# A change to a kernel

A Trainium2 kernel in raw Bass. Each change is traced through the code before it is run; then its result is given, and at the end why.

## The inputs

From the reference program:

~~~python
kernel_name = 'mk_adaln_ffn_d1_seqx_r2_5ca7ce'
_drawn_inputs = setup_inputs
def setup_inputs(seed: int=0):
    np.random.seed(seed)
    _w = jnp.asarray
    def _rec_inputs():
        import jax
        import jax.numpy as jnp
        _rk = jax.random.key(seed)
        x = -7.109e-05 + 0.9999 * jax.random.normal(jax.random.fold_in(_rk, 1), (32, 128, 2048), jnp.float32)
        _lenS = 128 - jax.random.randint(jax.random.fold_in(_rk, 7), (32,), 0, max(1, 128 // 4) + 1, jnp.int32)
        _lenS2 = 128 - jax.random.randint(jax.random.fold_in(_rk, 8), (32,), 0, max(1, 128 // 4) + 1, jnp.int32)
        itok_B_0_30 = jax.random.randint(jax.random.fold_in(_rk, 11), (32,), 0, 31, jnp.int32)
        return (x, itok_B_0_30)
    x, itok_B_0_30 = _rec_inputs()
    def _L0_cond_setup():
        import jax, jax.numpy as jnp
        import numpy as np
        B, C, D, T, S = (64, 128, 128, 2048, 32)
        key = jax.random.key(seed)
        k1, k2, k3 = jax.random.split(key, 3)
        x = jax.random.normal(k1, (B, C, T), dtype=jnp.float32)
        subjects = jax.random.randint(k2, (B,), 0, S, dtype=jnp.int64)
        weights = jax.random.normal(k3, (S, C, D), dtype=jnp.float32) * (1.0 / np.sqrt(C))
        return {'x': x, 'subjects': subjects, 'weights': weights}
    _L0_cond_all = _L0_cond_setup()
    _L0_cond_in = {k: v for k, v in _L0_cond_all.items() if k in ('weights',)}
    del _L0_cond_all
    def _L0_ffn_setup():
        import jax, jax.numpy as jnp
        import numpy as np
        BATCH, TOK, DIM, OUT = (4, 1024, 2048, 2048)
        E, R, TOP_K = (8, 16, 2)
        SCALING = 16.0 / R
        key = jax.random.key(seed)
        ks = jax.random.split(key, 6)
        return {'x': jax.random.normal(ks[0], (BATCH, TOK, DIM), dtype=jnp.float32), 'W_base': jax.random.normal(ks[1], (OUT, DIM), dtype=jnp.float32) / np.sqrt(DIM), 'b_base': jax.random.normal(ks[2], (OUT,), dtype=jnp.float32) * 0.01, 'W_gate': jax.random.normal(ks[3], (E, DIM), dtype=jnp.float32) * 0.01, 'A': jax.random.normal(ks[4], (E, R, DIM), dtype=jnp.float32) / np.sqrt(DIM), 'B': jax.random.normal(ks[5], (OUT, OUT // OUT * R * 0 + R), dtype=jnp.float32)[None].repeat(E, 0) * 0.0 + jax.random.normal(ks[5], (E, OUT, R), dtype=jnp.float32) * 0.02}
    _L0_ffn_all = _L0_ffn_setup()
    _L0_ffn_in = {k: v for k, v in _L0_ffn_all.items() if k in ('W_base', 'b_base', 'W_gate', 'A', 'B')}
    del _L0_ffn_all
    return {'x': x, 'itok_B_0_30': itok_B_0_30, 'L0_cond_weights': _L0_cond_in['weights'], 'L0_ffn_W_base': _L0_ffn_in['W_base'], 'L0_ffn_b_base': _L0_ffn_in['b_base'], 'L0_ffn_W_gate': _L0_ffn_in['W_gate'], 'L0_ffn_A': _L0_ffn_in['A'], 'L0_ffn_B': _L0_ffn_in['B']}
def setup_inputs(seed=0):
    import zlib
    import numpy as np
    out = dict(_drawn_inputs(seed))
    spreads = {}
    factors = {'L0_ffn_b_base': 8.0}
    for name, (base, spread) in spreads.items():
        noise = np.random.default_rng([zlib.crc32(name.encode()), seed]).standard_normal(out[name].shape)
        drawn = base * np.exp(spread * noise) if base else spread * noise
        out[name] = jnp.asarray(drawn.astype(out[name].dtype))
    for name, factor in factors.items():
        out[name] = (out[name] * factor).astype(out[name].dtype)
    return out
~~~

## The kernel

This version passes the check below. Parts that the changes do not touch are left out, as marked.

~~~python
from contextlib import ExitStack
import concourse.bass as bass
from concourse import mybir
P = 128
NB = 32
T = 2048
O = 2048
KC = T // P
OC = 512
NOC = O // OC
E, R = 8, 16
ER = E * R
HW = ER + E
GK = OC // P
NG = KC // GK
NW = O // P
SCALING = 16.0 / R
TOP = 2.0 ** 14
EXP_MASK = 0x7F800000
TINY = 2.0 ** -60
Y_DOWN = 2.0 ** -22
Y_UNIT = 2.0 ** -6
ALU = mybir.AluOpType
ACT = mybir.ActivationFunctionType
F32 = mybir.dt.float32
BF16 = mybir.dt.bfloat16
F16 = mybir.dt.float16
U32 = mybir.dt.uint32
I32 = mybir.dt.int32
AX_X = mybir.AxisListType.X
RMAX = bass.bass_isa.ReduceOp.max
# ... lines 32 to 44 stand in the diff
            return ctx.enter_context(nc.sbuf_tensor(name, shape, dt))
        def bank(name):
            return ctx.enter_context(nc.psum_tensor(name, [P, OC], F32))
        def sem(name):
            return ctx.enter_context(nc.semaphore(name))
        WT = sb("WT", [P, 2, KC, O], F16)
        AT = sb("AT", [P, 2, KC, HW], F16)
        BT = sb("BT", [P, 2, O], F16)
        inv_w = sb("inv_w", [P, O], BF16)
        inv_ag = sb("inv_ag", [P, HW])
        inv_b = sb("inv_b", [P, ER])
        bias = sb("bias", [P, O])
        X = [sb("x_even", [P, T]), sb("x_odd", [P, T])]
        XP = sb("x_parts", [P, 2, T], F16)
        Y = sb("y_parts", [P, 2, KC, P], F16)
        WC = sb("w_cond", [P, P])
        WCP = sb("w_cond_parts", [P, 2, P], F16)
        spare = sb("spare", [P, T])
        scaled_acc = sb("scaled_acc", [P, OC])
# ... lines 64 to 70 stand in the diff
        idx_sb = sb("idx", [1, NB], I32)
        amax = sb("amax", [P, 2])
        wait_taker = sb("wait_taker", [P, 2])
        amax_all = sb("amax_all", [P, 2])
        clamped = sb("clamped", [P, 2])
        pow2 = sb("pow2", [P, 2])
        rpow2 = sb("rpow2", [P, 2])
        xw_scale = sb("xw_scale", [P, 2])
        y_inv = sb("y_inv", [P, 2])
        row_max = sb("row_max", [P, 1])
# ... lines 81 to 87 stand in the diff
        exp_sum = sb("exp_sum", [P, 1])
        found = sb("found", [P, E])
        first = sb("first", [P, 1])
        pick1 = sb("pick1", [P, E])
        rest = sb("rest", [P, E])
        rest_max = sb("rest_max", [P, 1])
        pick2 = sb("pick2", [P, E])
        picked = sb("picked", [P, E])
        top_p = sb("top_p", [P, E])
        top_sum = sb("top_sum", [P, 1])
        rtop = sb("rtop", [P, 1])
        route = sb("route", [P, E])
        hw_max = sb("hw_max", [P, 1])
        hw_clamped = sb("hw_clamped", [P, 1])
        hw_pow2 = sb("hw_pow2", [P, 1])
        hw_rpow2 = sb("hw_rpow2", [P, 1])
        hw_scale = sb("hw_scale", [P, 1])
        hw_inv = sb("hw_inv", [P, 1])
# ... lines 106 to 111 stand in the diff
        stage = [X[1][:, :], bias[:, :], spare[:, :], xp_f32]
        STAGE_A, STAGE_G, STAGE_B, STAGE_BJ = range(4)
        STAGE_BT = STAGE_B
        idx_in = sem("idx_in")
        x_in = [sem("x_even_in"), sem("x_odd_in")]
        w_in = sem("w_in")
        stage_in = [sem(f"stage{i}_in") for i in range(4)]
        bias_in = sem("bias_in")
        out_done = [sem("out_even_done"), sem("out_odd_done")]
        consts = sem("consts")
        pool_chain = sem("pool_chain")
        amax_ready = sem("amax_ready")
        amax_shared = sem("amax_shared")
        xw_scale_ready = sem("xw_scale_ready")
        xw_hi = sem("xw_hi")
# ... lines 127 to 133 stand in the diff
        small_filled = sem("small_filled")
# ... lines 135 to 140 stand in the diff
        shifted_ready = sem("shifted_ready")
        exps_ready = sem("exps_ready")
        hw_ready = sem("hw_ready")
        hwT_filled = sem("hwT_filled")
        hwT_hi = sem("hwT_hi")
        hwT_ready = sem("hwT_ready")
        acc_done = sem("acc_done")
        acc_read = sem("acc_read")
        finished = sem("finished")
        dve_chain = sem("dve_chain")
        rows_w = w_base.rearrange("(n p) t -> n p t", p=P)
        a_rows = a_lora.rearrange("e r t -> (e r) t")
        b_rows = b_lora.rearrange("e (p j) r -> p e (j r)", p=P)
        bias_row = b_base.rearrange("(a o) -> a o", a=1).to_broadcast([P, O])
# ... lines 155 to 160 stand in the diff
            def load_xw(b, par):
                sp.dma_start(X[par][:, :], x[bass.ds(b, 1)].rearrange("a p t -> p (a t)")).then_inc(x_in[par], 16)
                row = sp.value_load(idx_sb[0:1, bass.ds(b, 1)], min_val=0, max_val=w_cond.shape[0] - 1)
                if not (isinstance(b, int) and b == 0):
                    sp.wait_ge(xw_parts, b)
                sp.dma_start(WC[:, :], w_cond[bass.ds(row, 1)].rearrange("a c d -> c (a d)")).then_inc(w_in, 16)
            def store(b, par):
                for oc in range(NOC):
                    sp.wait_ge(finished, b * NOC + (oc + 1))
                    sp.dma_start(out[bass.ds(b, 1), :, oc * OC:(oc + 1) * OC].rearrange("a p t -> p (a t)"),
                                 X[par][:, oc * OC:(oc + 1) * OC]).then_inc(out_done[par], 16)
            sp.dma_start(idx_sb[:, :], idx.rearrange("(a b) -> a b", a=1)).then_inc(idx_in, 16)
            sp.wait_ge(idx_in, 16)
            load_xw(0, 0)
            sp.dma_start(stage[STAGE_A], a_rows).then_inc(stage_in[STAGE_A], 16)
            sp.dma_start(stage[STAGE_G][0:E, :], w_gate).then_inc(stage_in[STAGE_G], 16)
            sp.dma_start(stage[STAGE_B].rearrange("p (e n) -> p e n", e=E), b_rows).then_inc(stage_in[STAGE_B], 16)
            for r in range(4):
                if r == 0:
                    sp.wait_ge(tr_filled, GROUP_A + NG)
                elif r == 1:
                    sp.wait_ge(small_filled, FILL_GT + 1)
                elif r == 2:
                    sp.wait_ge(bt_parts, 1)
                else:
                    sp.wait_ge(tr_filled, GROUP_B + NG)
                sp.dma_start(stage[r], rows_w[r]).then_inc(stage_in[r], 16)
            with sp.Fori(1, NW // 4) as q:
                for s in range(4):
                    sp.wait_ge(tr_filled, q * (4 * NG) + (GROUP_W + NG * (s - 3)))
                    sp.dma_start(stage[s], rows_w[bass.ds(q * 4 + s, 1)].rearrange("a p t -> p (a t)")
                                 ).then_inc(stage_in[s], 16)
            sp.wait_ge(tr_filled, GROUP_W + NG * (NW - 3))
            load_xw(1, 1)
            sp.wait_ge(tr_filled, GROUP_W + NG * (NW - 2))
# ... lines 196 to 212 left out
        @block.gpsimd
        def _(pool):
            nc.gpsimd.memset(ident[:, :], 0.0).then_inc(pool_chain, 1)
            pool.wait_ge(pool_chain, 1)
            nc.gpsimd.affine_select(out=ident[:, :], in_=ident[:, :], compare_op=ALU.not_equal, fill=1.0, base=0,
                                    pattern=[[-1, P]], channel_multiplier=1).then_inc(consts, 1)
            for e in range(E):
                nc.gpsimd.memset(iota_m8[:, e:e + 1], float(e - E)).then_inc(consts, 1)
            nc.gpsimd.memset(ones[:, :], 1.0).then_inc(consts, 1)
            def share_maxima(b):
                pool.wait_ge(amax_ready, b + 1)
                nc.gpsimd.tensor_tensor(wait_taker[:, :], amax[:, :], ones[:, 0:2], ALU.mult)
                nc.gpsimd.partition_all_reduce(amax_all[:, :], amax[:, :], P, RMAX).then_inc(amax_shared, 1)
            def add_bias(par):
                nc.gpsimd.tensor_tensor(X[par][:, :], X[par][:, :], bias[:, :], ALU.add).then_inc(bias_added, 1)
            pool.wait_ge(consts, E + 2)
            share_maxima(0)
            pool.wait_ge(stage_in[STAGE_B], 16)
            pool.wait_ge(tr_filled, NG)
            nc.gpsimd.tensor_copy(b_columns, b_staged).then_inc(b_reordered, 1)
            share_maxima(1)
            pool.wait_ge(bias_in, 16)
            pool.wait_ge(finished, NOC)
            add_bias(0)
            pool.wait_ge(xw_parts, 2)
            add_bias(1)
            with pool.Fori(0, (NB - 2) // 2) as i:
                for b, par in ((i * 2 + 2, 0), (i * 2 + 3, 1)):
                    share_maxima(b)
                    pool.wait_ge(xw_parts, b + 1)
                    add_bias(par)
        @block.scalar
        def _(act):
            def split_x_hi(b, par):
# ... lines 247 to 261 stand in the diff
            def split_w_hi(r, group):
# ... lines 263 to 270 stand in the diff
            def split_hwT_hi(b):
# ... lines 272 to 318 stand in the diff
            exp_row(NB - 1)
            split_hwT_hi(NB - 1)
        @block.vector
        def _(dve):
            chain = {"base": 0, "n": 0}
            def link(ins):
# ... lines 325 to 333 stand in the diff
                dve.wait_ge(w_in, 16 * (b + 1))
                nc.vector.tensor_reduce(amax[:, 1:2], WC[:, :], AX_X, ALU.max,
# ... lines 336 to 342 stand in the diff
                                                    in1=pow2[:, 1:2], op0=ALU.mult, op1=ALU.mult))
            def split_x_lo(b, par):
                dve.wait_ge(xw_hi, b + 1)
                nc.vector.scalar_tensor_tensor(out=XP[:, 1, :], in0=X[par][:, :], scalar=xw_scale[:, 0:1],
                                               in1=XP[:, 0, :], op0=ALU.mult, op1=ALU.subtract)
                nc.vector.scalar_tensor_tensor(out=WCP[:, 1, :], in0=WC[:, :], scalar=xw_scale[:, 1:2],
                                               in1=WCP[:, 0, :], op0=ALU.mult, op1=ALU.subtract).then_inc(xw_parts, 1)
            def split_lo(hi, dst, dst_hi, src, down=1.0):
# ... lines 351 to 378 stand in the diff
                                                    in1=inv_ag[:, :], op0=ALU.mult, op1=ALU.mult))
                link(nc.vector.tensor_reduce(neg_max[:, :], h[:, ER:HW], AX_X, ALU.max, negate=True))
                nc.vector.tensor_scalar(shifted[:, :], h[:, ER:HW], neg_max[:, :], None,
                                        ALU.add).then_inc(shifted_ready, 1)
                dve.wait_ge(shifted_ready, b + 1)
                link(nc.vector.scalar_tensor_tensor(out=found[:, :], in0=shifted[:, :], scalar=0.0, in1=iota_m8[:, :],
                                                    op0=ALU.is_equal, op1=ALU.mult))
                link(nc.vector.tensor_reduce(first[:, :], found[:, :], AX_X, ALU.min))
                link(nc.vector.tensor_scalar(pick1[:, :], iota_m8[:, :], first[:, :], None, ALU.is_equal))
                link(nc.vector.scalar_tensor_tensor(out=rest[:, :], in0=pick1[:, :], scalar=-1e38, in1=shifted[:, :],
                                                    op0=ALU.mult, op1=ALU.add))
                link(nc.vector.tensor_reduce(rest_max[:, :], rest[:, :], AX_X, ALU.max))
                link(nc.vector.scalar_tensor_tensor(out=found[:, :], in0=rest[:, :], scalar=rest_max[:, :],
                                                    in1=iota_m8[:, :], op0=ALU.is_equal, op1=ALU.mult))
                link(nc.vector.tensor_reduce(first[:, :], found[:, :], AX_X, ALU.min))
                link(nc.vector.tensor_scalar(pick2[:, :], iota_m8[:, :], first[:, :], None, ALU.is_equal))
                link(nc.vector.tensor_tensor(picked[:, :], pick1[:, :], pick2[:, :], ALU.add))
                dve.wait_ge(exps_ready, b + 1)
                link(nc.vector.reciprocal(rtop[:, :], exp_sum[:, :]))
                link(nc.vector.scalar_tensor_tensor(out=top_p[:, :], in0=exps[:, :], scalar=rtop[:, :],
                                                    in1=picked[:, :], op0=ALU.mult, op1=ALU.mult))
                link(nc.vector.tensor_reduce(top_sum[:, :], top_p[:, :], AX_X, ALU.add))
                link(nc.vector.reciprocal(rtop[:, :], top_sum[:, :]))
                link(nc.vector.tensor_scalar(route[:, :], top_p[:, :], rtop[:, :], SCALING, ALU.mult, ALU.mult))
                link(nc.vector.tensor_tensor(hw[:, :, :], h[:, 0:ER].rearrange("p (e r) -> p e r", e=E),
                                             route[:, :].rearrange("p (e a) -> p e a", a=1).to_broadcast([P, E, R]),
                                             ALU.mult))
# ... lines 406 to 412 stand in the diff
            def split_hwT_lo(b):
                dve.wait_ge(hwT_hi, b + 1)
                nc.vector.scalar_tensor_tensor(out=hwT[:, 1, :], in0=small[:, 0:P], scalar=1.0, in1=hwT[:, 0, :],
                                               op0=ALU.mult, op1=ALU.subtract).then_inc(hwT_ready, 1)
            def finish(b, par, oc, half):
                cols = bass.ds(oc * OC, OC)
                if not (isinstance(b, int) and b == 0):
                    dve.wait_ge(finished, b * NOC + oc)
                dve.wait_ge(acc_done, b * NOC + oc + 1)
                nc.vector.scalar_tensor_tensor(out=scaled_acc[:, :], in0=acc[half][:, :], scalar=y_inv[:, par:par + 1],
                                               in1=inv_w[:, cols], op0=ALU.mult, op1=ALU.mult)
                nc.vector.scalar_tensor_tensor(out=X[par][:, cols], in0=delta[half][:, :], scalar=hw_inv[:, :],
                                               in1=X[par][:, cols], op0=ALU.mult, op1=ALU.add).then_inc(acc_read, 1)
                dve.wait_ge(acc_read, b * NOC + oc + 1)
                nc.vector.tensor_tensor(X[par][:, cols], X[par][:, cols], scaled_acc[:, :], ALU.add).then_inc(finished, 1)
# ... lines 428 to 473 stand in the diff
                chain["base"], chain["n"] = q * (4 * per_block) + (start - 4 * per_block), 0
# ... lines 475 to 487 stand in the diff
                split_hwT_lo(b)
                find_x_maxima(b + 1, 1 - par, n)
                scale_x(b + 1, 1 - par)
                split_x_lo(b + 1, 1 - par)
                dve.wait_ge(bias_added, b + 1)
# ... lines 493 to 499 stand in the diff
                for k, (b, par, n) in enumerate(((i * 2 + 1, 1, i + 1), (i * 2 + 2, 0, i + 1))):
                    chain["base"], chain["n"] = i * (2 * per_row) + (start + k * per_row), 0
                    period(b, par, n)
                    assert chain["n"] == per_row, chain["n"]
            chain["base"], chain["n"] = start + (NB - 2) * per_row, 0
            routing(NB - 1, 1)
            split_hwT_lo(NB - 1)
            dve.wait_ge(bias_added, NB)
            for oc in range(NOC):
                finish(NB - 1, 1, oc, oc % 2)
        @block.tensor
        def _(pe):
            def three(dst, lhs, rhs, start, stop):
# ... lines 513 to 529 stand in the diff
                mm.then_inc(h_ready, 1)
            def base_step(oc, half, k):
                cols = bass.ds(oc * OC, OC)
                three(acc[half][:, :], [Y[:, s, k, :] for s in range(2)], [WT[:, s, k, cols] for s in range(2)],
                      k == 0, k == KC - 1)
            def delta_step(oc, half):
                cols = bass.ds(oc * OC, OC)
                three(delta[half][:, :], [hwT[:, s, :] for s in range(2)], [BT[:, s, cols] for s in range(2)],
                      True, True).then_inc(acc_done, 1)
            def transpose_hw(b):
                pe.wait_ge(hw_ready, b + 1)
                nc.tensor.transpose(small[:, 0:P], hw[:, :, :].rearrange("p e r -> p (e r)"),
                                    ident[:, :]).then_inc(hwT_filled, 1)
            def spread_scales(parity, ready, emptied, p=P):
# ... lines 544 to 613 stand in the diff
                        base_step(oc, oc % 2, k)
                        if oc == 1 and k == GK - 1:
                            pe.wait_ge(hwT_ready, b + 1)
                            delta_step(0, 0)
# ... lines 618 to 624 stand in the diff
                        delta_step(oc, oc % 2)
            with pe.Fori(1, NB - 1) as b:
                period(b)
            period(NB - 1, last=True)
_INS = ['x', 'itok_B_0_30', 'L0_cond_weights', 'L0_ffn_W_base', 'L0_ffn_b_base', 'L0_ffn_W_gate', 'L0_ffn_A',
        'L0_ffn_B']
_OUTS = [((NB, P, O), 'float32')]
def kernel(**inputs):
    import numpy as _np
    import concourse.bacc as _bacc
    from concourse import mybir as _mybir
    from concourse.bass_utils import run_bass_kernel_spmd as _run
    nc = _bacc.Bacc("TRN2", target_bir_lowering=False, num_devices=1)
    arrays, args = {}, []
    for name in _INS:
        a = _np.ascontiguousarray(inputs[name])
        arrays[f"in_{name}_dram"] = a
        args.append(nc.dram_tensor(f"in_{name}_dram", a.shape, _mybir.dt.from_np(a.dtype), kind="ExternalInput").ap())
    for i, (shape, dtype) in enumerate(_OUTS):
        dt = _mybir.dt.from_np(_np.dtype(dtype))
        args.append(nc.dram_tensor(f"out_{i}_dram", shape, dt, kind="ExternalOutput").ap())
    adaln_ffn_kernel(nc, *args)
    r = _run(nc, [arrays], core_ids=[0])
    got = tuple(r.results[0][f"out_{i}_dram"] for i in range(len(_OUTS)))
    return got[0]
~~~

## The check

Each version is built for the chip and then run in the instruction-level simulator with its race detector on. The run must end, and the outputs must be finite and agree with the reference within bounds. A version can fail by a data race, a semaphore race, a deadlock, NaN or inf, wrong values, a read of memory that it has not written, or a refusal by the build. The simulator fills memory that was never written with NaN and refuses most reads of bytes that still belong to an earlier tile.

## Change 1, to the kernel above

~~~diff
--- before.py
+++ after.py
@@ -32,13 +32,13 @@
 GROUP_A = NG
 GROUP_B = 2 * NG
 GROUP_W = 3 * NG
-HI_W = 2 * NG
-FILL_A, FILL_G, FILL_GT, FILL_B, FILL_W = range(5)
-ROWS_A, ROWS_G, ROWS_B, ROWS_W = range(4)
+SPLIT_W = 2 * NG
+FILL_A, FILL_G, FILL_GT, FILL_W, FILL_B = range(5)
+ROWS_A, ROWS_G, ROWS_W, ROWS_B = range(4)
 def group_y(b):
     return b * NG + (GROUP_W + NG * NW - NG)
-def hi_y(b):
-    return b * NG + (HI_W + NG * NW - NG)
+def split_y(b):
+    return b * NG + (SPLIT_W + NG * NW - NG)
 def adaln_ffn_kernel(nc, x, idx, w_cond, w_base, b_base, w_gate, a_lora, b_lora, out):
     with ExitStack() as ctx:
         def sb(name, shape, dt=F32):
@@ -64,7 +64,7 @@
         h = sb("h", [P, HW])
         hw = sb("hw", [P, E, R])
         hwT = sb("hwT", [P, 2, P], F16)
-        diag = sb("diag", [P, 2, P])
+        diag = sb("diag", [P, 2, 2, P])
         ident = sb("ident", [P, P])
         ones = sb("ones", [P, P])
         iota_m8 = sb("iota_m8", [P, E])
@@ -81,7 +81,7 @@
         row_clamped = sb("row_clamped", [P, 1])
         row_pow2 = sb("row_pow2", [P, 1])
         row_rpow2 = sb("row_rpow2", [P, 1])
-        row_scale = sb("row_scale", [P, 2])
+        b_scale = sb("b_scale", [P, 1])
         neg_max = sb("neg_max", [P, 1])
         shifted = sb("shifted", [P, E])
         exps = sb("exps", [P, E])
@@ -106,6 +106,7 @@
         acc = [bank("acc0"), bank("acc1")]
         delta = [bank("delta0"), bank("delta1")]
         tr = [bank("tr0"), bank("tr1")]
+        ring = tr + [acc[1], delta[1]]
         h_ps = bank("h_ps")
         small = bank("small")
         xp_f32 = XP[:, :, :].rearrange("p s t -> p (s t)").bitcast(F32)
@@ -127,7 +128,6 @@
         xw_parts = sem("xw_parts")
         bias_added = sem("bias_added")
         rows_scale = sem("rows_scale")
-        rows_scaled = sem("rows_scaled")
         tr_filled = sem("tr_filled")
         tr_hi = sem("tr_hi")
         tr_emptied = sem("tr_emptied")
@@ -135,6 +135,7 @@
         small_hi = sem("small_hi")
         small_emptied = sem("small_emptied")
         b_reordered = sem("b_reordered")
+        bt_copied = sem("bt_copied")
         bt_hi = sem("bt_hi")
         bt_parts = sem("bt_parts")
         h_ready = sem("h_ready")
@@ -155,6 +156,8 @@
         NJ = O // P
         b_staged = stage[STAGE_B].rearrange("p (e j r) -> p e j r", e=E, j=NJ)
         b_columns = stage[STAGE_BJ].rearrange("p (j e r) -> p e j r", e=E, j=NJ)
+        def chunks(banks, j):
+            return banks[j % len(banks)][:, :].rearrange("p (k n) -> p k n", k=GK)
         block = ctx.enter_context(nc.Block())
         @block.sync
         def _(sp):
@@ -247,15 +250,10 @@
                 act.wait_ge(xw_scale_ready, b + 1)
                 nc.scalar.activation(XP[:, 0, :], X[par][:, :], ACT.Copy, scale=xw_scale[:, 0:1])
                 nc.scalar.activation(WCP[:, 0, :], WC[:, :], ACT.Copy, scale=xw_scale[:, 1:2]).then_inc(xw_hi, 1)
-            def split_y_hi(group, hi, j):
+            def split_y_hi(group, banks, j):
                 act.wait_ge(tr_filled, group + j + 1)
-                nc.scalar.activation(Y[:, 0, GK * j:GK * (j + 1), :],
-                                     tr[j % 2][:, :].rearrange("p (k n) -> p k n", k=GK),
+                nc.scalar.activation(Y[:, 0, GK * j:GK * (j + 1), :], chunks(banks, j),
                                      ACT.Copy, scale=Y_DOWN).then_inc(tr_hi, 1)
-            def scale_rows(n, rows):
-                act.wait_ge(rows_scale, n + 1)
-                nc.scalar.activation(rows, rows, ACT.Copy,
-                                     scale=row_scale[0:rows.shape[0], 0:1]).then_inc(rows_scaled, 1)
             def copy_scales(fill, dst):
                 act.wait_ge(small_filled, fill + 1)
                 nc.scalar.copy(dst, small[:, 0:dst.shape[1]]).then_inc(small_emptied, 1)
@@ -263,8 +261,7 @@
                 for j in range(NG):
                     act.wait_ge(tr_filled, group + j + 1)
                     nc.scalar.activation(WT[:, 0, GK * j:GK * (j + 1), bass.ds(r * P, P)],
-                                         tr[j % 2][:, :].rearrange("p (k n) -> p k n", k=GK),
-                                         ACT.Copy).then_inc(tr_hi, 1)
+                                         chunks(ring, j), ACT.Copy).then_inc(tr_hi, 1)
             def exp_row(b):
                 act.wait_ge(shifted_ready, b + 1)
                 nc.scalar.activation(exps[:, :], shifted[:, :], ACT.Exp, accum_out=exp_sum[:, :]).then_inc(exps_ready, 1)
@@ -272,47 +269,45 @@
                 act.wait_ge(hwT_filled, b + 1)
                 nc.scalar.activation(hwT[:, 0, :], small[:, 0:P], ACT.Copy).then_inc(hwT_hi, 1)
             split_x_hi(0, 0)
-            scale_rows(ROWS_A, stage[STAGE_A])
-            for j in range(NG):
-                split_y_hi(0, 0, j)
-            scale_rows(ROWS_G, stage[STAGE_G][0:E, :])
+            for j in range(NG):
+                split_y_hi(0, ring, j)
             copy_scales(FILL_A, inv_ag[:, 0:ER])
             for j in range(NG):
                 act.wait_ge(tr_filled, GROUP_A + j + 1)
-                nc.scalar.activation(AT[:, 0, GK * j:GK * (j + 1), 0:ER],
-                                     tr[j % 2][:, :].rearrange("p (k n) -> p k n", k=GK), ACT.Copy).then_inc(tr_hi, 1)
+                nc.scalar.activation(AT[:, 0, GK * j:GK * (j + 1), 0:ER], chunks(ring, j), ACT.Copy).then_inc(tr_hi, 1)
             copy_scales(FILL_G, inv_ag[:, ER:HW])
             act.wait_ge(small_filled, FILL_GT + 1)
             nc.scalar.activation(AT[:, 0, :, ER:HW], small[:, 0:KC * E].rearrange("p (k e) -> p k e", k=KC),
                                  ACT.Copy).then_inc(small_hi, 1)
+            bt_cols = stage[STAGE_BT].rearrange("q (p j) -> q j p", j=NJ)
+            for j in range(NG):
+                act.wait_ge(tr_filled, GROUP_B + j + 1)
+                nc.scalar.copy(bt_cols[:, GK * j:GK * (j + 1), :], chunks(ring, j)).then_inc(bt_copied, 1)
+            copy_scales(FILL_W, inv_w[:, 0:P])
+            split_w_hi(0, GROUP_W)
             act.wait_ge(rows_scale, ROWS_B + 1)
-            nc.scalar.activation(BT[:, 0, :], stage[STAGE_BT], ACT.Copy, scale=row_scale[:, 0:1]).then_inc(bt_hi, 1)
+            nc.scalar.activation(BT[:, 0, :], stage[STAGE_BT], ACT.Copy, scale=b_scale[:, 0:1]).then_inc(bt_hi, 1)
             copy_scales(FILL_B, inv_b[:, :])
             exp_row(0)
-            scale_rows(ROWS_W, stage[0])
-            copy_scales(FILL_W, inv_w[:, 0:P])
             for r in range(1, 4):
-                scale_rows(ROWS_W + r, stage[r])
-                split_w_hi(r - 1, GROUP_W + NG * (r - 1))
-                if r == 1:
+                if r == 2:
                     split_hwT_hi(0)
-                copy_scales(FILL_W + r, inv_w[:, r * P:(r + 1) * P])
+                copy_scales(FILL_W + 1 + r, inv_w[:, r * P:(r + 1) * P])
+                split_w_hi(r, GROUP_W + NG * r)
             with act.Fori(1, NW // 4) as q:
                 for s in range(4):
                     r = q * 4 + s
-                    scale_rows(r + ROWS_W, stage[s])
-                    split_w_hi(r - 1, r * NG + (GROUP_W - NG))
-                    copy_scales(r + FILL_W, inv_w[:, bass.ds(r * P, P)])
-            split_w_hi(NW - 1, GROUP_W + NG * (NW - 1))
+                    copy_scales(r + (FILL_W + 1), inv_w[:, bass.ds(r * P, P)])
+                    split_w_hi(r, r * NG + GROUP_W)
             split_x_hi(1, 1)
             for j in range(NG):
-                split_y_hi(group_y(1), hi_y(1), j)
+                split_y_hi(group_y(1), tr, j)
             def period(b, par):
                 exp_row(b)
                 split_hwT_hi(b)
                 split_x_hi(b + 1, 1 - par)
                 for j in range(NG):
-                    split_y_hi(group_y(b + 1), hi_y(b + 1), j)
+                    split_y_hi(group_y(b + 1), tr, j)
             with act.Fori(0, (NB - 2) // 2) as i:
                 period(i * 2 + 1, 1)
                 period(i * 2 + 2, 0)
@@ -325,9 +320,9 @@
                 chain["n"] += 1
                 ins.then_inc(dve_chain, 1)
                 dve.wait_ge(dve_chain, chain["base"] + chain["n"])
-            def power_of_two(dst, top, src, mask_in):
-                link(nc.vector.tensor_scalar(mask_in, src, TINY, None, ALU.max))
-                link(nc.vector.tensor_scalar(dst.bitcast(U32), mask_in.bitcast(U32), EXP_MASK, None, ALU.bitwise_and))
+            def power_of_two(dst, src, clamped):
+                link(nc.vector.tensor_scalar(clamped, src, TINY, None, ALU.max))
+                link(nc.vector.tensor_scalar(dst.bitcast(U32), clamped.bitcast(U32), EXP_MASK, None, ALU.bitwise_and))
             def find_x_maxima(b, par, n):
                 dve.wait_ge(x_in[par], 16 * (n + 1))
                 nc.vector.tensor_reduce(amax[:, 0:1], X[par][:, :], AX_X, ALU.max, apply_absolute_value=True)
@@ -336,7 +331,7 @@
                                         apply_absolute_value=True).then_inc(amax_ready, 1)
             def scale_x(b, par):
                 dve.wait_ge(amax_shared, b + 1)
-                power_of_two(pow2[:, :], TOP, amax_all[:, :], clamped[:, :])
+                power_of_two(pow2[:, :], amax_all[:, :], clamped[:, :])
                 link(nc.vector.reciprocal(rpow2[:, :], pow2[:, :]))
                 nc.vector.tensor_scalar(xw_scale[:, :], rpow2[:, :], TOP, None, ALU.mult).then_inc(xw_scale_ready, 1)
                 link(nc.vector.scalar_tensor_tensor(out=y_inv[:, par:par + 1], in0=pow2[:, 0:1], scalar=Y_UNIT,
@@ -351,28 +346,27 @@
                 dve.wait_ge(tr_hi, hi + 1)
                 nc.vector.scalar_tensor_tensor(out=dst, in0=src, scalar=down, in1=dst_hi,
                                                op0=ALU.mult, op1=ALU.subtract).then_inc(tr_emptied, 1)
-            def bank_chunks(j):
-                return tr[j % 2][:, :].rearrange("p (k n) -> p k n", k=GK)
-            def split_y_lo(hi, j):
+            def split_y_lo(hi, banks, j):
                 ks = slice(GK * j, GK * (j + 1))
-                split_lo(hi + j, Y[:, 1, ks, :], Y[:, 0, ks, :], bank_chunks(j), Y_DOWN)
+                split_lo(hi + j, Y[:, 1, ks, :], Y[:, 0, ks, :], chunks(banks, j), Y_DOWN)
             def split_w_lo(r, hi):
                 for j in range(NG):
                     ks = slice(GK * j, GK * (j + 1))
-                    split_lo(hi + j, WT[:, 1, ks, bass.ds(r * P, P)], WT[:, 0, ks, bass.ds(r * P, P)], bank_chunks(j))
-            def scale_of_rows(rows, parity, diag_used, scaled):
+                    split_lo(hi + j, WT[:, 1, ks, bass.ds(r * P, P)], WT[:, 0, ks, bass.ds(r * P, P)], chunks(ring, j))
+            def scale_of_rows(rows, parity, before, scale_dst=None):
                 p = rows.shape[0]
                 link(nc.vector.tensor_reduce(row_max[0:p, :], rows, AX_X, ALU.max, apply_absolute_value=True))
-                power_of_two(row_pow2[0:p, :], TOP, row_max[0:p, :], row_clamped[0:p, :])
+                power_of_two(row_pow2[0:p, :], row_max[0:p, :], row_clamped[0:p, :])
                 link(nc.vector.reciprocal(row_rpow2[0:p, :], row_pow2[0:p, :]))
-                if diag_used is not None:
-                    dve.wait_ge(small_filled, diag_used)
-                nc.vector.tensor_scalar(diag[0:p, parity, :], ident[0:p, :], row_pow2[0:p, :], 1.0 / TOP,
-                                        ALU.mult, ALU.mult)
-                if scaled is not None:
-                    dve.wait_ge(rows_scaled, scaled)
-                nc.vector.tensor_scalar(row_scale[0:p, 0:1], row_rpow2[0:p, :], TOP, None,
-                                        ALU.mult).then_inc(rows_scale, 1)
+                for used, count in before:
+                    dve.wait_ge(used, count)
+                if scale_dst is None:
+                    nc.vector.tensor_scalar(diag[0:p, parity, 0, :], ident[0:p, :], row_rpow2[0:p, :], TOP,
+                                            ALU.mult, ALU.mult)
+                else:
+                    nc.vector.tensor_scalar(scale_dst, row_rpow2[0:p, :], TOP, None, ALU.mult)
+                nc.vector.tensor_scalar(diag[0:p, parity, 1, :], ident[0:p, :], row_pow2[0:p, :], 1.0 / TOP,
+                                        ALU.mult, ALU.mult).then_inc(rows_scale, 1)
             def routing(b, par):
                 dve.wait_ge(h_ready, b + 1)
                 link(nc.vector.scalar_tensor_tensor(out=h[:, :], in0=h_ps[:, 0:HW], scalar=y_inv[:, par:par + 1],
@@ -406,7 +400,7 @@
                 hw_flat = hw[:, :, :].rearrange("p e r -> p (e r)")
                 link(nc.vector.tensor_tensor(hw_flat, hw_flat, inv_b[:, :], ALU.mult))
                 link(nc.vector.tensor_reduce(hw_max[:, :], hw_flat, AX_X, ALU.max, apply_absolute_value=True))
-                power_of_two(hw_pow2[:, :], TOP, hw_max[:, :], hw_clamped[:, :])
+                power_of_two(hw_pow2[:, :], hw_max[:, :], hw_clamped[:, :])
                 link(nc.vector.reciprocal(hw_rpow2[:, :], hw_pow2[:, :]))
                 nc.vector.tensor_scalar(hw_inv[:, :], hw_pow2[:, :], 1.0 / TOP, None, ALU.mult)
                 nc.vector.tensor_scalar(hw_flat, hw_flat, hw_rpow2[:, :], TOP, ALU.mult, ALU.mult).then_inc(hw_ready, 1)
@@ -428,46 +422,47 @@
             find_x_maxima(0, 0, 0)
             dve.wait_ge(consts, E + 2)
             dve.wait_ge(stage_in[STAGE_A], 16)
-            scale_of_rows(stage[STAGE_A], ROWS_A % 2, None, None)
+            scale_of_rows(stage[STAGE_A], 0, [])
             scale_x(0, 0)
             split_x_lo(0, 0)
             dve.wait_ge(stage_in[STAGE_G], 16)
-            scale_of_rows(stage[STAGE_G][0:E, :], ROWS_G % 2, None, 1)
-            for j in range(NG):
-                split_y_lo(0, j)
+            scale_of_rows(stage[STAGE_G][0:E, :], 1, [])
+            for j in range(NG):
+                split_y_lo(0, ring, j)
             for j in range(NG):
                 ks = slice(GK * j, GK * (j + 1))
-                split_lo(NG + j, AT[:, 1, ks, 0:ER], AT[:, 0, ks, 0:ER], bank_chunks(j))
+                split_lo(NG + j, AT[:, 1, ks, 0:ER], AT[:, 0, ks, 0:ER], chunks(ring, j))
             dve.wait_ge(small_hi, 1)
             nc.vector.scalar_tensor_tensor(out=AT[:, 1, :, ER:HW],
                                            in0=small[:, 0:KC * E].rearrange("p (k e) -> p k e", k=KC), scalar=1.0,
                                            in1=AT[:, 0, :, ER:HW], op0=ALU.mult,
                                            op1=ALU.subtract).then_inc(small_emptied, 1)
-            bt_cols = stage[STAGE_BT].rearrange("q (p j) -> q j p", j=NJ)
-            for j in range(NG):
-                dve.wait_ge(tr_filled, GROUP_B + j + 1)
-                nc.vector.tensor_copy(bt_cols[:, GK * j:GK * (j + 1), :], bank_chunks(j)).then_inc(tr_emptied, 1)
-            dve.wait_ge(tr_emptied, GROUP_B + NG)
-            scale_of_rows(stage[STAGE_BT], ROWS_B % 2, FILL_A + 1, 2)
+            dve.wait_ge(stage_in[0], 32)
+            scale_of_rows(stage[0], 0, [(tr_filled, GROUP_A + NG)])
+            dve.wait_ge(bt_copied, NG)
+            scale_of_rows(stage[STAGE_BT], 1, [(small_filled, FILL_GT + 1)], b_scale[:, :])
+            split_w_lo(0, SPLIT_W)
+            dve.wait_ge(stage_in[1], 32)
+            scale_of_rows(stage[1], 0, [(tr_filled, GROUP_W + NG)])
             dve.wait_ge(bt_hi, 1)
-            nc.vector.scalar_tensor_tensor(out=BT[:, 1, :], in0=stage[STAGE_BT], scalar=row_scale[:, 0:1],
+            nc.vector.scalar_tensor_tensor(out=BT[:, 1, :], in0=stage[STAGE_BT], scalar=b_scale[:, :],
                                            in1=BT[:, 0, :], op0=ALU.mult, op1=ALU.subtract).then_inc(bt_parts, 1)
             dve.wait_ge(small_emptied, FILL_B + 1)
             routing(0, 0)
-            for r in range(4):
-                dve.wait_ge(stage_in[r], 16 * (2 if r < 3 else 1))
-                scale_of_rows(stage[r], (ROWS_W + r) % 2, [FILL_G + 1, FILL_B + 1, FILL_W + 1, FILL_W + 2][r], 2 + r)
-                if r > 0:
-                    split_w_lo(r - 1, HI_W + NG * (r - 1))
-                if r == 1:
-                    split_hwT_lo(0)
+            split_w_lo(1, SPLIT_W + NG)
+            dve.wait_ge(stage_in[2], 32)
+            scale_of_rows(stage[2], 1, [(small_filled, FILL_B + 1)])
+            split_hwT_lo(0)
+            dve.wait_ge(stage_in[3], 16)
+            scale_of_rows(stage[3], 0, [(tr_filled, GROUP_W + NG * 2)])
+            split_w_lo(2, SPLIT_W + NG * 2)
             def w_blocks(q):
                 for s in range(4):
                     r = q * 4 + s
                     dve.wait_ge(stage_in[s], (q + (2 if s < 3 else 1)) * 16)
-                    scale_of_rows(stage[s], (ROWS_W + s) % 2, r + (FILL_W - 1), r + 2)
-                    split_w_lo(r - 1, r * NG + (HI_W - NG))
-                dve.wait_ge(small_emptied, q * 4 + FILL_W)
+                    scale_of_rows(stage[s], (s + 1) % 2, [(tr_filled, r * NG + (GROUP_W - NG))])
+                    split_w_lo(r - 1, r * NG + (SPLIT_W - NG))
+                dve.wait_ge(small_emptied, q * 4 + (FILL_W + 1))
                 finish(0, 0, q - 1, 0)
             start, per_block = chain["n"], 4
             with dve.Fori(1, NW // 4) as q:
@@ -475,13 +470,13 @@
                 w_blocks(q)
                 assert chain["n"] == 4 * per_block
             chain["base"], chain["n"] = start + (NW - 4) * per_block, 0
-            split_w_lo(NW - 1, HI_W + NG * (NW - 1))
-            dve.wait_ge(small_emptied, FILL_W + NW)
+            split_w_lo(NW - 1, SPLIT_W + NG * (NW - 1))
+            dve.wait_ge(small_emptied, FILL_W + 1 + NW)
             find_x_maxima(1, 1, 0)
             scale_x(1, 1)
             split_x_lo(1, 1)
             for j in range(NG):
-                split_y_lo(hi_y(1), j)
+                split_y_lo(split_y(1), tr, j)
             finish(0, 0, NOC - 1, 1)
             def period(b, par, n):
                 routing(b, par)
@@ -493,7 +488,7 @@
                 for oc in range(NOC - 1):
                     finish(b, par, oc, oc % 2)
                 for j in range(NG):
-                    split_y_lo(hi_y(b + 1), j)
+                    split_y_lo(split_y(b + 1), tr, j)
                 finish(b, par, NOC - 1, (NOC - 1) % 2)
             start, per_row = chain["base"] + chain["n"], 26
             with dve.Fori(0, (NB - 2) // 2) as i:
@@ -513,17 +508,17 @@
                 nc.tensor.matmul(dst, lhs[0], rhs[0], start=start, stop=False)
                 nc.tensor.matmul(dst, lhs[0], rhs[1], start=False, stop=False)
                 return nc.tensor.matmul(dst, lhs[1], rhs[0], start=False, stop=stop)
-            def cond_group(group, j):
-                if not (isinstance(group, int) and group + j < 2):
-                    pe.wait_ge(tr_emptied, group + j - 1)
+            def cond_group(emptied, banks, j):
+                if emptied is not None:
+                    pe.wait_ge(tr_emptied, emptied)
                 for c in range(GK):
                     ks = slice((GK * j + c) * P, (GK * j + c + 1) * P)
-                    mm = three(tr[j % 2][:, c * P:(c + 1) * P], [XP[:, s, ks] for s in range(2)],
+                    mm = three(banks[j % len(banks)][:, c * P:(c + 1) * P], [XP[:, s, ks] for s in range(2)],
                                [WCP[:, s, :] for s in range(2)], True, True)
                 mm.then_inc(tr_filled, 1)
-            def lora_features(b, group):
+            def lora_features(b, splits):
                 for j in range(NG):
-                    pe.wait_ge(tr_emptied, group + j + 1)
+                    pe.wait_ge(tr_emptied, splits + (j + 1))
                     for k in range(GK * j, GK * (j + 1)):
                         mm = three(h_ps[:, 0:HW], [Y[:, s, k, :] for s in range(2)], [AT[:, s, k, :] for s in range(2)],
                                    k == 0, k == KC - 1)
@@ -544,70 +539,72 @@
                 pe.wait_ge(rows_scale, ready)
                 if emptied is not None:
                     pe.wait_ge(small_emptied, emptied)
-                nc.tensor.matmul(small[:, 0:p], ones[0:p, :], diag[0:p, parity, 0:p],
+                nc.tensor.matmul(small[:, 0:p], ones[0:p, :], diag[0:p, parity, 1, 0:p],
                                  start=True, stop=True).then_inc(small_filled, 1)
-            def transpose_group(src, group, j):
-                pe.wait_ge(tr_emptied, group + j - 1)
+            def transpose_group(rows, parity, used, j):
+                pe.wait_ge(*used)
                 for c in range(GK):
-                    t = nc.tensor.transpose(tr[j % 2][:, c * P:(c + 1) * P], src(GK * j + c), ident[:, :])
-                t.then_inc(tr_filled, 1)
-            def chunk_of(rows):
-                return lambda k: rows[:, k * P:(k + 1) * P]
+                    dst = ring[j][:, c * P:(c + 1) * P]
+                    chunk = rows[:, (GK * j + c) * P:(GK * j + c + 1) * P]
+                    if parity is None:
+                        mm = nc.tensor.transpose(dst, chunk, ident[:, :])
+                    else:
+                        mm = nc.tensor.matmul(dst, chunk, diag[:, parity, 0, :], start=True, stop=True)
+                mm.then_inc(tr_filled, 1)
             pe.wait_ge(xw_parts, 1)
             for j in range(NG):
-                cond_group(0, j)
+                cond_group(None, ring, j)
             pe.wait_ge(consts, E + 2)
-            spread_scales(ROWS_A % 2, ROWS_A + 1, None)
-            pe.wait_ge(rows_scaled, 1)
-            for j in range(NG):
-                transpose_group(chunk_of(stage[STAGE_A]), GROUP_A, j)
-            spread_scales(ROWS_G % 2, ROWS_G + 1, FILL_A + 1, E)
-            pe.wait_ge(rows_scaled, 2)
+            spread_scales(0, ROWS_A + 1, None)
+            for j in range(NG):
+                transpose_group(stage[STAGE_A], 0, (tr_emptied, j + 1), j)
+            spread_scales(1, ROWS_G + 1, FILL_A + 1, E)
             pe.wait_ge(small_emptied, FILL_G + 1)
             for k in range(KC):
-                t = nc.tensor.transpose(small[:, k * E:(k + 1) * E], stage[STAGE_G][0:E, k * P:(k + 1) * P],
-                                        ident[0:E, 0:E])
-            t.then_inc(small_filled, 1)
+                mm = nc.tensor.matmul(small[:, k * E:(k + 1) * E], stage[STAGE_G][0:E, k * P:(k + 1) * P],
+                                      diag[0:E, 1, 0, 0:E], start=True, stop=True)
+            mm.then_inc(small_filled, 1)
             pe.wait_ge(b_reordered, 1)
             for j in range(NG):
-                transpose_group(chunk_of(stage[STAGE_BJ]), GROUP_B, j)
-            pe.wait_ge(small_emptied, FILL_GT + 1)
+                transpose_group(stage[STAGE_BJ], None, (tr_emptied, NG + j + 1), j)
+            spread_scales(0, ROWS_W + 1, FILL_GT + 1)
+            for j in range(NG):
+                transpose_group(stage[0], 0, (bt_copied, j + 1), j)
             lora_features(0, 0)
-            spread_scales(ROWS_B % 2, ROWS_B + 1, None)
-            for r in range(4):
-                spread_scales((ROWS_W + r) % 2, ROWS_W + r + 1, FILL_W + r)
-                pe.wait_ge(rows_scaled, 3 + r)
-                for j in range(NG):
-                    transpose_group(chunk_of(stage[r]), GROUP_W + NG * r, j)
-                if r == 0:
-                    pe.wait_ge(small_emptied, FILL_W + 1)
+            spread_scales(1, ROWS_B + 1, FILL_W + 1)
+            for r in range(1, 4):
+                if r == 2:
+                    pe.wait_ge(small_emptied, FILL_W + 2 + 1)
                     transpose_hw(0)
                     pe.wait_ge(hwT_ready, 1)
+                spread_scales((r + 1) % 2, ROWS_B + r + 1, FILL_W + 1 + r)
+                for j in range(NG):
+                    transpose_group(stage[r], (r + 1) % 2, (tr_emptied, SPLIT_W + NG * (r - 1) + j + 1), j)
             beside = {(s, j): [] for s in range(4) for j in range(NG)}
             for k, slot in zip(range(KC), [(0, 1), (0, 1), (0, 2), (0, 2), (0, 3), (0, 3), (1, 0), (1, 0), (1, 1),
                                            (1, 2), (1, 3), (2, 0), (2, 0), (2, 1), (2, 2), (2, 3)]):
                 beside[slot].append(k)
             with pe.Fori(1, NW // 4) as q:
                 for s in range(4):
-                    spread_scales((ROWS_W + s) % 2, q * 4 + (ROWS_W + s + 1), q * 4 + (FILL_W + s))
-                    pe.wait_ge(rows_scaled, q * 4 + (3 + s))
+                    spread_scales((s + 1) % 2, q * 4 + (ROWS_B + s + 1), q * 4 + (FILL_W + 1 + s))
                     for j in range(NG):
-                        transpose_group(chunk_of(stage[s]), q * (4 * NG) + (GROUP_W + NG * s), j)
+                        transpose_group(stage[s], (s + 1) % 2,
+                                        (tr_emptied, q * (4 * NG) + (SPLIT_W + NG * (s - 1) + j + 1)), j)
                         for k in beside[s, j]:
                             base_step(q - 1, 0, k)
                     if s == 2:
                         delta_step(q - 1, 0)
-            pe.wait_ge(tr_emptied, GROUP_W + NG * NW)
-            pe.wait_ge(small_emptied, FILL_W + NW)
+            pe.wait_ge(tr_emptied, SPLIT_W + NG * NW)
+            pe.wait_ge(small_emptied, FILL_W + 1 + NW)
             for k in range(KC):
                 base_step(NOC - 1, 1, k)
                 if k in (9, 11, 13, 15):
                     if k == 9:
                         pe.wait_ge(xw_parts, 2)
-                    cond_group(group_y(1), (k - 9) // 2)
+                    cond_group(split_y(1) + (k - 9) // 2 - 1, tr, (k - 9) // 2)
             delta_step(NOC - 1, 1)
             def period(b, last=False):
-                lora_features(b, group_y(b))
+                lora_features(b, split_y(b))
                 for oc in range(NOC):
                     pe.wait_ge(acc_read, b * NOC + (oc - 1))
                     for k in range(KC):
@@ -618,7 +615,7 @@
                         if oc == NOC - 1 and k % GK == GK - 1 and not last:
                             if k == GK - 1:
                                 pe.wait_ge(xw_parts, b + 2)
-                            cond_group(group_y(b + 1), k // GK)
+                            cond_group(split_y(b + 1) + (k // GK - 1), tr, k // GK)
                     if oc == 0:
                         transpose_hw(b)
                     else:
~~~

### Trace

1. Hunks in order.
- Constants: `HI_W` becomes `SPLIT_W` = 8; FILL order A0 G1 GT2 W3 B4; ROWS order A0 G1 W2 B3.
- `diag` grows to [P,2,2,P]; `row_scale` becomes `b_scale` [P,1]; `ring` = tr0, tr1, acc1, delta1.
- Semaphores: `rows_scaled` goes, `bt_copied` comes. `chunks` picks a bank.
- ACT: in-place row scaling goes; ACT takes the B column copies; W0 moves ahead of B.
- DVE: `scale_of_rows` writes diag(scale) and diag(1/scale), with a list of waits.
- PE: row groups become matmuls against diag(scale), over four banks; waits are renumbered.

2. Counter bases. `tr_filled`: Y to 4, A to 8, B to 12, W to 76. `tr_hi` and `tr_emptied` no longer count B: Y 4, A 8, W 72. `GROUP_W` = 12 and `SPLIT_W` = 8 match. `split_y(1)` = 4+8+64-4 = 72 and `group_y(1)` = 76 also match.

3. Ring at the start. `cond_group(None, ring, j)` fills four distinct banks with no earlier user, so no wait is needed. A group j waits `tr_emptied >= j+1` (Y low part read). B group j waits 5+j (A low part read). W0 group j waits `bt_copied >= j+1`, after the ACT copy out of that bank. No PE write meets an ACT or DVE read of the same bank, and the DVE low split waits `tr_hi`, so the two readers are ordered too.

4. Does `small` keep its turn with the new order? Fills: A1, G2, GT3, W0 4, B5, W1 6, W2 7, W3 8, W4 9. PE waits emptied 1, 2, 3 (`FILL_GT + 1`), 4 (`FILL_W + 1`), 5, 6, then 7, 8. ACT copies wait `fill + 1` with the same numbers. `small_emptied` has two incrementers, but DVE's third precedes fill 4, which precedes ACT's fourth: no wait can be met by the wrong one. `transpose_hw(0)` waits emptied 6, and fill 7 follows `hwT_ready`.

5. `rows_scale`: A1, G2, W0 3, B4, W1 5, W2 6, W3 7, W4 8. DVE issues them in that order. PE waits `ROWS_W + 1` = 3, `ROWS_B + 1` = 4, r=1: 5, and in the loop at q=1, s=0: 4+3+0+1 = 8. They agree.

6. Can `diag` be overwritten while PE reads it? Parity 0: A ends at tr_filled 8, W0 scaling waits 8; W0 ends at 16, W1 waits 16; W1 ends at 20, W3 waits `GROUP_W + NG * 2` = 20. Parity 1: G and GT end at small_filled 3, B waits 3; B's spread is small_filled 5, W2 waits 5; W2 ends at 24, W4 waits 4*4+8 = 24. W5: 28, the end of W3. W15: 68, the end of W13. The A, G and W spreads each precede their groups on PE, and the Trainium skill's TensorE page says matmuls complete in program order, so the later increment covers it.

7. Stage buffers. W0 lands in stage 0 after tr_filled 8; W1 in stage 1 after small_filled 3; W2 in `spare` after `bt_parts`, which follows ACT's high read through `bt_hi`; W3 in XP after 12. At q=1, s=0 the DMA waits 16, the end of W0. DVE's row reduction finished before `rows_scale`, on which PE waited. With no in-place write left, removing `rows_scaled` strips no needed order.

8. B path. ACT writes `bt_cols` in `spare`; Pool's read of the old bytes precedes `b_reordered`, which PE awaited. DVE reduces after `bt_copied >= 4`. ACT reads after rows_scale 4. DVE's own later read of `b_scale` is the same-engine hazard; `dve.wait_ge(bt_hi, 1)` follows ACT's wait on rows_scale, so the write has landed.

9. Deadlock through the prologue? DVE scales W0 (tr_filled 8), then waits `bt_copied`, which ACT gives before needing fill 4. PE runs B, fill 4, W0, lora, fill 5 (rows_scale 4, emptied 4). DVE scales B before `split_w_lo(0)`, so rows_scale 4 does not depend on PE's next step. ACT: W0 high, BT high, fill 5 copy, `exp_row(0)`; DVE: W1 scale (16), BT low, emptied 5, routing. PE W1 needs only 5/5 and W0's low splits. Then W1 low, W2 scale and hwT follow. No cycle.

10. `lora_features(0, 0)` lost its own GT wait. AT low for gates is covered by the preceding spread's emptied 3, AT for LoRA by `tr_emptied` 8 before B's last group. Y is covered by its own waits.

11. Loop trips. q=1, s=0: groups wait 16+8-4+j+1 = 21+j, W3's low chunk j. `split_w_lo(3, 20)` waits tr_hi 21+j. `base_step(0,0,k)` first runs after 22, with k=0,1 in chunk 0; k=4,5 come after 24. `acc[0]` reuse at q=2 follows DVE's `finish` through W8's rows_scale. `finish` waits emptied 4q+4 = 8 at q=1, when inv_w columns 0..511 are filled. At q=3 the pattern ends with W15 at tr_filled 76.

12. acc1 and delta1 return. PE waits `tr_emptied >= 72` and emptied 20 (3+1+16) before `base_step(NOC-1, 1, k)`. All ring reads have ended. The y groups then wait 71, 72, 73, 74 on two banks: j=2 needs j=0's split, which is 73. In `period`, b+1's j=0 waits `split_y(b+1) - 1`, the earlier j=2 split. Correct.

13. `chain`: reduce, two in `power_of_two`, reciprocal = 4 = `per_block`; `per_row` stays 26.

14. Operands. GT matmul: lhsT 8 partitions by 128, rhs 8 by 8, out [128,8], all fp32 SBUF into PSUM. Each product column has one nonzero term times a power of two, so the scaled transpose keeps its value if the fp32 multiply is exact; zero times finite data stays zero. Rows of `diag` beyond E at parity 1 are not read until written in full. ACT's strided copy from PSUM to SBUF is an allowed direction.

15. Space per partition: the large tensors come to 209,984 bytes with `diag` at 2,048; index 128, ten E-wide tiles 320, and about 25 scalars at 32 bytes 800, giving 211,232. The roughly 208 KiB usable is 212,992. It fits.

16. SP lines 196 to 212 are left out, so their use of renamed constants cannot be seen; nothing printed there conflicts. Riskiest access: ring use of acc1 and delta1, closed by `pe.wait_ge(tr_emptied, SPLIT_W + NG * NW)`. The forecast is a pass.

Verdict before the run: it passes the check (chance of passing: 88 in 100).

### Result

The version passed the check.

## Why change 1 passed

A near version deadlocked:

~~~text
DeadlockException: Deadlock detected!
simulate(): machine quiescent with 66 timeline(s) still parked — deadlock:
  core 0 I-1980: parked on SemWait { wait: SyncWait { sync_type: semaphore, id: 122, ant_name: Some("tr_emptied"), wait_mode: sem_ge_imm, wait_value: Some(9), wait_reg: None }, receive_overhead_ns: 29 }
  core 0 I-382: parked on SemWait { wait: SyncWait { sync_type: semaphore, id: 113, ant_name: Some("amax_ready"), wait_mode: sem_ge_imm, wait_value: Some(2), wait_reg: None }, receive_overhead_ns: 35 }
[cut]
~~~

From that version to this one (the hunks that bear on the fault; 13 others are left out):

~~~diff
--- before.py
+++ after.py
@@ -542,6 +542,6 @@
                 nc.tensor.matmul(small[:, 0:p], ones[0:p, :], diag[0:p, parity, 1, 0:p],
                                  start=True, stop=True).then_inc(small_filled, 1)
-            def transpose_group(rows, parity, group, j):
-                pe.wait_ge(tr_emptied, group + (j - 3))
+            def transpose_group(rows, parity, used, j):
+                pe.wait_ge(*used)
                 for c in range(GK):
                     dst = ring[j][:, c * P:(c + 1) * P]
@@ -567,8 +567,8 @@
             pe.wait_ge(b_reordered, 1)
             for j in range(NG):
-                transpose_group(stage[STAGE_BJ], None, GROUP_B, j)
+                transpose_group(stage[STAGE_BJ], None, (tr_emptied, NG + j + 1), j)
             spread_scales(0, ROWS_W + 1, FILL_GT + 1)
             for j in range(NG):
-                transpose_group(stage[0], 0, GROUP_W, j)
+                transpose_group(stage[0], 0, (bt_copied, j + 1), j)
             lora_features(0, 0)
             spread_scales(1, ROWS_B + 1, FILL_W + 1)
@@ -580,5 +580,5 @@
                 spread_scales((r + 1) % 2, ROWS_B + r + 1, FILL_W + 1 + r)
                 for j in range(NG):
-                    transpose_group(stage[r], (r + 1) % 2, GROUP_W + NG * r, j)
+                    transpose_group(stage[r], (r + 1) % 2, (tr_emptied, SPLIT_W + NG * (r - 1) + j + 1), j)
             beside = {(s, j): [] for s in range(4) for j in range(NG)}
             for k, slot in zip(range(KC), [(0, 1), (0, 1), (0, 2), (0, 2), (0, 3), (0, 3), (1, 0), (1, 0), (1, 1),
@@ -589,10 +589,11 @@
                     spread_scales((s + 1) % 2, q * 4 + (ROWS_B + s + 1), q * 4 + (FILL_W + 1 + s))
                     for j in range(NG):
-                        transpose_group(stage[s], (s + 1) % 2, q * (4 * NG) + (GROUP_W + NG * s), j)
+                        transpose_group(stage[s], (s + 1) % 2,
+                                        (tr_emptied, q * (4 * NG) + (SPLIT_W + NG * (s - 1) + j + 1)), j)
                         for k in beside[s, j]:
                             base_step(q - 1, 0, k)
                     if s == 2:
                         delta_step(q - 1, 0)
-            pe.wait_ge(tr_emptied, GROUP_W + NG * NW)
+            pe.wait_ge(tr_emptied, SPLIT_W + NG * NW)
             pe.wait_ge(small_emptied, FILL_W + 1 + NW)
             for k in range(KC):
~~~

The change takes the B column copies off `tr_emptied`: ACT now counts them on `bt_copied`. `tr_filled` still counts B, so W0 starts at `GROUP_W` = 12 filled groups, while only 8 splits (Y 4, A 4) have been counted as emptied. A wait for W0's banks taken from the fill count could therefore never be met. The line that keeps it right is `transpose_group(stage[0], 0, (bt_copied, j + 1), j)`, which names the reader that really frees ring bank j, ACT's copy of B group j.

The near version waited `pe.wait_ge(tr_emptied, group + (j - 3))`. For W0, j = 0 that is 12 - 3 = 9, the value in the message; no other wait printed for that version gives 9. The ninth `tr_emptied` is W0's own first `split_w_lo`, which needs `tr_hi` 9, which needs `tr_filled` 13, the very group that was waiting: a cycle. The Pool wait for `amax_ready` 2 is `share_maxima(1)`, likely a follow-on, since DVE reaches row 1's maxima only after the W blocks.

Later groups wait on `SPLIT_W`-based counts: W1 gives 9 to 12, W0's splits. The rule comes from the code's counts; the message confirms the cycle.

The trace in hindsight. The forecast was right. Steps 2 and 3 decided it: step 2 separates the two bases ("`GROUP_W` = 12 and `SPLIT_W` = 8 match") and step 3 ties W0 to `bt_copied >= j+1`; step 9 then follows the prologue without a cycle. One wording in step 2 is wrong: `tr_hi` did not count B before either, since `HI_W` was already `2 * NG` and DVE copied B with no high split; only `tr_emptied` stopped counting it. Step 16 rests on left-out SP lines, and step 14 leaves "if the fp32 multiply is exact" open. The pass shows that the left-out lines do no harm and that the product is close enough for the bounds in the simulator, though not that it is exact; it also settles the fit in step 15, whose 32-byte scalar size was assumed. The exactness on a chip was not run. Step 16 names the return of acc1 and delta1 as riskiest, whereas the near failure lay at W0's wait.

To carry over. To carry over, as a rule: when one user of a bank ring moves its release to another semaphore, recount every wait on the old one: fill and release counts no longer share a base, and the group after the moved user must follow the new semaphore's count, by its own wait or through an engine that has waited on it.
